# Pre-norm causal attention with memory keys and block-quantised feed-forward

A Trainium2 kernel in Tile, and a series of changes to it. Each change is traced through the code, then its result is given.

The kernel works on four batches of 1024 rows: normalisation, 16-head causal attention over memory plus sequence keys, an output projection with residual, then a second normalisation and a feed-forward layer whose operands are rounded in blocks of 32. For each group of four heads, `run` makes 14 steps of two half-steps; TensorE computes this group's scores and, for the row maxima, those of the next group, VectorE reduces the latter to maxima, ScalarE takes the exponential, and `times_v` follows two steps behind. Most other work is cut into units with a cost and a `ready` test: `begin` emits a unit's first stage, and `tick` emits its later stages a fixed number of half-steps afterwards. In `run`, apart from `urgent`, only the head of `todo` may start, on a budget `share` that grows by `rate` and is capped at 2.5; units not yet begun pass to the next run through `carry`. The kernel is written under `tc.manual_schedule()`, so emission order matters: counters such as `held` and `done` keep writers ahead of readers and tiles within their slots.

## The inputs

The reference program's inputs, by name, type and shape:

~~~text
x: float32 [4, 1024, 256]
ctx_1024: float32 [4, 77, 256]
L0_xattn_Wq: float32 [256, 256]
L0_xattn_Wkv: float32 [256, 512]
L0_xattn_Wout: float32 [256, 256]
L0_xattn_bout: float32 [256]
L0_ffn_w_fc: float32 [1024, 256]
L0_ffn_b_fc: float32 [1024]
L0_ffn_w_proj: float32 [256, 1024]
L0_ffn_b_proj: float32 [256]
~~~

## The kernel

This version passes the check below.

~~~python
from collections import deque
from contextlib import ExitStack
import concourse.bass as bass
import concourse.tile as tile
from concourse import mybir
from concourse._compat import with_exitstack
from concourse.masks import make_identity
F32 = mybir.dt.float32
BF16 = mybir.dt.bfloat16
I32 = mybir.dt.int32
AF = mybir.ActivationFunctionType
ALU = mybir.AluOpType
AX = mybir.AxisListType
PSUM = bass.MemoryType.PSUM
P = 128
HEADS = 16
HD = 16
PAD = 32
HPC = P // HD
MXR = 1
HPG = 4
NG = HEADS // HPG
ICW = 512
EPS = 1e-5
NEG = -1e30
QBLK = 32
MBITS = 3
def merge(*lists):
    items = []
    for n, units in enumerate(lists):
        for i, u in enumerate(units):
            items.append(((i + 0.5) / len(units), n, u))
    items.sort(key=lambda t: t[:2])
    return [u for _, _, u in items]
@with_exitstack
def kernel_body(
    ctx: ExitStack,
    tc: tile.TileContext,
    x: bass.AP,
    mem: bass.AP,
    wq: bass.AP,
    wkv: bass.AP,
    wout: bass.AP,
    bout: bass.AP,
    w_fc: bass.AP,
    b_fc: bass.AP,
    w_proj: bass.AP,
    b_proj: bass.AP,
    out: bass.AP,
):
    nc = tc.nc
    B, N, D = x.shape
    M = mem.shape[1]
    HID = w_fc.shape[0]
    NT = N // P
    TT = B * NT
    KC = D // P
    HC = HID // P
    scale = HD ** -0.5
    xf = x.flatten_outer_dims()
    of = out.flatten_outer_dims()
    const = ctx.enter_context(tc.tile_pool(name="const", bufs=1))
    small = ctx.enter_context(tc.tile_pool(name="small", bufs=4))
    mode = ExitStack()
    mode.enter_context(tc.manual_schedule())
    wq_sb = const.tile([P, KC, D], F32, name="wq_sb")
    wk_sb = const.tile([P, KC, D], F32, name="wk_sb")
    wv = const.tile([P, KC, D], F32, name="wv")
    wo_sb = const.tile([P, KC, D], F32, name="wo_sb")
    for w, src in ((wk_sb, wkv[:, 0:D]), (wq_sb, wq), (wv, wkv[:, D : 2 * D]), (wo_sb, wout)):
        nc.scalar.dma_start(out=w, in_=src.rearrange("(k p) n -> p k n", p=P))
    ident = const.tile([P, P], F32, name="ident")
    make_identity(nc, ident)
    ZW = ICW - P
    tri = const.tile([P, ICW], F32, name="tri")
    nc.gpsimd.memset(tri, 0.0)
    nc.gpsimd.affine_select(
        out=tri[:, ZW:], in_=tri[:, ZW:], compare_op=ALU.is_ge, fill=NEG, base=0,
        pattern=[[-1, P]], channel_multiplier=1,
    )
    ones3 = const.tile([3, P], BF16, name="ones3")
    nc.gpsimd.memset(ones3, 1.0)
    ident4 = ident.rearrange("p (c r) -> p c r", r=PAD)
    negrow = const.tile([P, 1], F32, name="negrow")
    nc.vector.tensor_reduce(negrow, ident4[:, :, MXR], axis=AX.X, op=ALU.add, negate=True)
    identb = const.tile([P, P], BF16, name="identb")
    nc.vector.tensor_copy(identb, ident)
    NBIAS = 2 * D + HID
    bias3 = const.tile([3, NBIAS], BF16, name="bias3")
    B_OUT, B_PROJ, B_FC = 0, D, 2 * D
    def bias_parts(tile_of, lo, srcs):
        n = sum(src.shape[0] for src in srcs)
        braw = tile_of(n)
        at = 0
        for src in srcs:
            nc.scalar.dma_start(
                out=braw[:, at : at + src.shape[0]], in_=src.partition_broadcast(3)
            )
            at += src.shape[0]
        bacc_ = tile_of(n)
        part = tile_of(n).bitcast(BF16)[:, 0:n]
        into = bias3[:, lo : lo + n]
        def emit():
            for r in range(3):
                nc.vector.tensor_copy(part, braw)
                if r == 0:
                    nc.vector.tensor_scalar(bacc_, part, ident[0:3, 0:1], None, ALU.mult)
                else:
                    nc.vector.scalar_tensor_tensor(
                        bacc_ if r < 2 else into, part, ident[0:3, r : r + 1], bacc_,
                        ALU.mult, ALU.add,
                    )
                if r < 2:
                    nc.vector.tensor_sub(braw, braw, part)
        return emit
    wfcT = const.tile([P, KC, HID], BF16, name="wfcT")
    wprT = const.tile([P, HC, D], BF16, name="wprT")
    def stats(src, mv, t):
        st = small.tile([P, 6], F32, name="st")
        nc.vector.bn_stats(st, src)
        nc.vector.bn_aggr(mv[:, t, :], st)
    def inv_std(mv, rstd, t0, t1):
        n = t1 - t0
        v = small.tile([P, n], F32, name="v")
        nc.vector.tensor_scalar(v, mv[:, t0:t1, 1], EPS, None, ALU.add)
        y = small.tile([P, n], F32, name="y")
        nc.vector.tensor_scalar(
            y.bitcast(I32), v.bitcast(I32), -0.5, float(0x5F3759DF), ALU.mult, ALU.add
        )
        e = small.tile([P, n], F32, name="e")
        for step in range(3):
            nc.vector.tensor_mul(e, y, y)
            nc.vector.tensor_mul(e, e, v)
            nc.vector.tensor_scalar(e, e, -0.5, 1.5, ALU.mult, ALU.add)
            nc.vector.tensor_mul(y if step < 2 else rstd[:, t0:t1], y, e)
    def quant_steps(src, n, tag):
        nb = n // QBLK
        amax = small.tile([P, nb], F32, name=f"amax{tag}")
        nc.vector.tensor_reduce(
            amax, src.rearrange("p (n k) -> p n k", k=QBLK), axis=AX.X, op=ALU.max,
            apply_absolute_value=True,
        )
        mag = small.tile([P, nb], F32, name=f"mag{tag}")
        nc.vector.tensor_scalar(
            mag.bitcast(I32), amax.bitcast(I32), 0x7F800000, 0x00400000,
            ALU.bitwise_and, ALU.bitwise_or,
        )
        nc.vector.tensor_scalar(
            mag, mag, 1.5 * 2.0 ** -126, 2.0 ** (23 - MBITS), ALU.max, ALU.mult
        )
        return mag
    def quant_round(src, mag, dst):
        n = src.shape[-1]
        magb = mag.unsqueeze(2).broadcast_to([P, n // QBLK, QBLK])
        src3 = src.rearrange("p (n k) -> p n k", k=QBLK)
        nc.vector.tensor_tensor(src3, src3, magb, ALU.add)
        nc.gpsimd.tensor_tensor(
            dst.rearrange("p (n k) -> p n k", k=QBLK), src3, magb, ALU.subtract
        )
    mv1 = const.tile([P, TT, 2], F32, name="mv1")
    rstd1 = const.tile([P, TT], F32, name="rstd1")
    mv2 = const.tile([P, TT, 2], F32, name="mv2")
    rstd2 = const.tile([P, TT], F32, name="rstd2")
    with ExitStack() as actx:
        ap = lambda name, bufs, **kw: actx.enter_context(tc.tile_pool(name=name, bufs=bufs, **kw))
        keep = ap("keep", 1)
        xtp = ap("xtp", 1)
        xnp = ap("xnp", 2)
        osp = ap("osp", 2)
        opp = ap("opp", 3)
        rbp = ap("rbp", 1)
        X2 = 10
        xrp = ap("xrp", X2)
        HBUF = 4
        hp_ = ap("hp", HBUF)
        ffn = ap("ffn", 2)
        dram = ap("dram", 2, space=bass.MemoryType.DRAM)
        work = ap("work", 4)
        ptp = ap("ptp", 6)
        ps_st = ap("ps_st", 2, space=PSUM)
        ps_av = ap("ps_av", 1, space=PSUM)
        ps_s = ap("ps_s", 3, space=PSUM)
        KEYS = M + N
        NJ = -(-KEYS // P)
        NIC = N // ICW
        VP, VOFF, SUMROW = 2 * HD + 3, (0, 3), (1, PAD - 1)
        vaugs = [keep.tile([P, NJ, HPC * VP], F32, name=f"vaug{i}") for i in range(2)]
        NQK = 4
        qTs = [keep.tile([P, N], F32, name=f"qT{i}") for i in range(NQK)]
        kTs = [keep.tile([P, KEYS], F32, name=f"kT{i}") for i in range(NQK)]
        qk_st = keep.tile([P, KEYS], F32, name="qk_st")
        mxps = [keep.tile([P, 2 * HPG * NT // 2], F32, name=f"mxp{i}") for i in range(2)]
        for i in range(2):
            nc.gpsimd.memset(mxps[i], 0.0)
        for i in range(2):
            nc.gpsimd.memset(qTs[i], 0.0)
        for i in range(2):
            nc.scalar.copy(kTs[i], negrow.broadcast_to([P, KEYS]))
        def clear_units():
            units = [lambda: nc.gpsimd.memset(vaugs[0], 1.0)]
            for i in range(2, NQK):
                units.append(lambda i=i: nc.gpsimd.memset(qTs[i], 0.0))
                units.append(
                    lambda i=i: nc.gpsimd.tensor_copy(kTs[i], negrow.broadcast_to([P, KEYS]))
                )
            return units + [lambda: nc.gpsimd.memset(vaugs[1], 1.0)]
        junk = keep.tile([P, ICW], BF16, name="junk")
        def s_tile(shape, dtype=F32):
            return ps_s.tile(shape, dtype, tag="s", name="s_ps")
        xT, o_pk, sums = {}, {}, {}
        normed = {b: 0 for b in range(B)}
        projected = {b: 0 for b in range(B)}
        HN = NT // 2
        xn = {}
        def cost(us, unit):
            first = unit[0] if isinstance(unit, list) else unit
            first.cost = us
            return unit
        XH = XQ = 4
        held = {"xh": 0, "xq": 0, "hq": 0, "rb": 0}
        def room(tag, bufs):
            return lambda: held[tag] < bufs
        def load_unit(b, half):
            def emit():
                t0 = b * NT + half * HN
                xn[b, half] = xnp.tile([P, HN, D], F32, name="xn")
                for i in range(0, HN, 2):
                    nc.sync.dma_start(
                        out=xn[b, half][:, i : i + 2, :],
                        in_=xf[(t0 + i) * P : (t0 + i + 2) * P, :].rearrange(
                            "(t p) d -> p t d", p=P
                        ),
                    )
            return emit
        def stats_unit(b, part):
            def emit():
                half, i = divmod(part * 2, HN)
                for j in range(i, i + 2):
                    stats(xn[b, half][:, j, :], mv1, b * NT + half * HN + j)
                if i + 2 == HN:
                    inv_std(mv1, rstd1, b * NT + half * HN, b * NT + (half + 1) * HN)
            return cost(1.5, emit)
        def norm_unit(b, it):
            t = b * NT + it
            got = {}
            def scale_rows():
                held["xh"] += 1
                xh = work.tile([P, D], F32, name="xh")
                nc.vector.tensor_scalar(
                    xh, xn[b, it // HN][:, it % HN, :], mv1[:, t, 0:1], rstd1[:, t : t + 1],
                    ALU.subtract, ALU.mult,
                )
                got["xh"] = xh
            def turn():
                if it == 0:
                    assert b == 0 or projected[b - 1] == 2 * KC
                    xT[b] = xtp.tile([P, KC, KEYS], F32, name="xT")
                tp = s_tile([P, KC, P])
                for k in range(KC):
                    nc.tensor.transpose(tp[:, k, :], got["xh"][:, k * P : (k + 1) * P], ident)
                held["xh"] -= 1
                nc.scalar.copy(xT[b][:, :, M + it * P : M + (it + 1) * P], tp)
                normed[b] += 1
            scale_rows.ready = room("xh", XH)
            return cost(0.8, [scale_rows, turn])
        def mem_unit(b):
            got = {}
            def fetch():
                held["xh"] += 1
                got["m"] = work.tile([P, D], F32, name="xh")
                nc.sync.dma_start(out=got["m"][:M, :], in_=mem[b])
            def turn():
                tp = s_tile([P, KC, M])
                for k in range(KC):
                    nc.tensor.transpose(
                        tp[:, k, :], got["m"][:M, k * P : (k + 1) * P], ident[0:M, 0:M]
                    )
                held["xh"] -= 1
                nc.scalar.copy(xT[b][:, :, 0:M], tp)
                normed[b] += 1
            fetch.ready = room("xh", XH)
            return cost(0.5, [fetch, turn])
        def v_unit(b, jt):
            def emit():
                assert normed[b] == NT + 1
                nj = min(P, KEYS - jt * P)
                vp = s_tile([P, D])
                for k in range(KC):
                    nc.tensor.matmul(
                        vp[:nj, :], xT[b][:, k, jt * P : jt * P + nj], wv[:, k, :],
                        start=(k == 0), stop=(k == KC - 1),
                    )
                base = vaugs[b % 2][:nj, jt, :]
                nc.scalar.copy(
                    bass.AP(
                        base.tensor, base.offset,
                        [base.ap[0], [VP, HPC], [VOFF[1], 2], [2, HD]],
                    ),
                    vp[:nj, :].rearrange("p (q e d) -> p q e d", e=2, d=HD),
                )
            return emit
        def qk_unit(hh, which, part):
            def emit():
                b, hi = divmod(hh, KC)
                assert normed[b] == NT + 1
                if which == "q":
                    w, first, total = wq_sb, M, N
                else:
                    w, first, total = wk_sb, 0, KEYS
                lo = part * ICW
                n = min(ICW, total - lo)
                pp = s_tile([P, ICW])
                for k in range(KC):
                    nc.tensor.matmul(
                        pp[:, :n],
                        w[:, k, hi * P : (hi + 1) * P],
                        xT[b][:, k, first + lo : first + lo + n],
                        start=(k == 0),
                        stop=(k == KC - 1),
                    )
                nc.scalar.copy(qk_st[:, lo : lo + n], pp[:, :n])
                projected[b] += lo + n == total
            return cost(1.0, emit)
        def move_unit(hh, which):
            def emit():
                into, n = (qTs, N) if which == "q" else (kTs, KEYS)
                GR = HPG * HD
                for i in range(2):
                    t = into[(hh * 2 + i) % NQK]
                    nc.sync.dma_start(out=t[0:P:2, :], in_=qk_st[i * GR : (i + 1) * GR, 0:n])
                    if which == "q":
                        nc.sync.dma_start(out=t[MXR:P:PAD, :], in_=t[MXR + 2 : P : PAD, :])
            return emit
        def batch_units(b):
            first = [load_unit(b, 0), load_unit(b, 1)]
            units = []
            for half in range(2):
                units += [stats_unit(b, half * HN // 2 + i) for i in range(HN // 2)]
                units += [norm_unit(b, half * HN + i) for i in range(HN)]
            return first, units + [mem_unit(b)]
        def v_units(b):
            return [v_unit(b, jt) for jt in range(NJ)]
        def k_units(hh):
            return [qk_unit(hh, "k", p) for p in range(-(-KEYS // ICW))]
        def q_units(hh):
            return [qk_unit(hh, "q", p) for p in range(NIC)] + [move_unit(hh, "q")]
        def max_pieces():
            pieces = []
            for it in range(NT):
                n = M + (it + 1) * P
                many = -(-n // ICW)
                step = -(-n // (2 * many)) * 2
                cuts = [min(i * step, n) for i in range(many + 1)]
                pieces += [(it, cuts[i], cuts[i + 1], i, many) for i in range(many)]
            return pieces
        mxs = {}
        def max_matmul(kk, piece, c, sp):
            it, lo, hi, _, _ = piece
            rows = slice(c * PAD, (c + 1) * PAD)
            nc.tensor.matmul(
                sp[:, 0 : hi - lo], qTs[kk % NQK][rows, it * P : (it + 1) * P],
                kTs[kk % NQK][rows, lo:hi],
                start=True, stop=True,
            )
        def max_reduce(kk, piece, c, sp):
            it, lo, hi, i, many = piece
            w = hi - lo
            if i == 0:
                before = -3.0e38
            else:
                before = mxs[kk, it, c][:, i - 1 : i]
            if i == many - 1:
                col = (it // 4 * HPG + c) * 4 + it % 4
                into = mxps[kk % 2][:, col : col + 1]
                mask = tri[:, ICW - w : ICW]
            else:
                if i == 0:
                    mxs[kk, it, c] = small.tile([P, 2], F32, name="mx", bufs=8)
                into = mxs[kk, it, c][:, i : i + 1]
                mask = tri[:, 0:w]
            if i == 0 and many > 1:
                nc.vector.tensor_reduce(into, sp[:, 0:w], axis=AX.X, op=ALU.max)
            else:
                nc.vector.tensor_tensor_reduce(
                    junk[:, 0:w], sp[:, 0:w], mask, 1.0, before, ALU.add, ALU.max, into
                )
        def put_max(kk, half):
            mt = small.tile([P, PAD], F32, name="mt")
            nc.vector.transpose(mt, mxps[kk % 2])
            NQ, NI = P // PAD, ICW // P
            md = dram.tile([NQ, 2, HPG, NI, PAD], F32, name="md")
            nc.sync.dma_start(out=md.rearrange("q f c i j -> (q f c i) j"), in_=mt)
            nc.sync.dma_start(
                out=qTs[kk % NQK][MXR:P:PAD, half * ICW : (half + 1) * ICW].rearrange(
                    "c (i q j) -> c i q j", q=NQ, j=PAD
                ),
                in_=md[:, half].rearrange("q c i j -> c i q j"),
            )
        def score_pieces():
            pieces = []
            for ic in range(NIC):
                for t in range(NJ):
                    i0 = max(0, t * P - M, ic * ICW)
                    if i0 < (ic + 1) * ICW:
                        pieces.append((t, ic, i0, (ic + 1) * ICW))
            return pieces
        PIECES = score_pieces()
        LAST = {ic: max(n for n, p in enumerate(PIECES) if p[1] == ic) for ic in range(NIC)}
        pts, av = {}, {}
        def score_matmul(kk, n, c, st, e):
            t, ic, i0, i1 = PIECES[n]
            nj = min(P, KEYS - t * P)
            rows = slice(c * PAD, (c + 1) * PAD)
            nc.tensor.matmul(
                st[:nj, e, : i1 - i0], kTs[kk % NQK][rows, t * P : t * P + nj],
                qTs[kk % NQK][rows, i0:i1],
                start=True, stop=True,
            )
        def score_exp(kk, n, pair, st):
            t, ic, i0, i1 = PIECES[n]
            nj = min(P, KEYS - t * P)
            w = i1 - i0
            pt = ptp.tile([P, 2, ICW], F32, name="pt")
            nc.scalar.activation(pt[:nj, :, :w], st[:nj, :, :w], AF.Exp, scale=scale)
            base = i0 - (t * P - M)
            behind = min(w, nj - 1 - base)
            if behind > 0:
                nc.gpsimd.affine_select(
                    out=pt[:nj, :, :behind], in_=pt[:nj, :, :behind], compare_op=ALU.is_ge,
                    fill=0.0, base=base, pattern=[[0, 2], [1, behind]], channel_multiplier=-1,
                )
            pts[kk, n, pair] = pt
        def times_v(kk, n, part):
            b, g = divmod(kk, NG)
            t, ic, i0, i1 = PIECES[n]
            nj = min(P, KEYS - t * P)
            w = i1 - i0
            cut = w // 4 * 2 if w >= ICW // 2 else w
            lo, hi = (0, cut) if part == 0 else (cut, w)
            if t == 0 and part == 0:
                av[kk, ic] = ps_av.tile([P, ICW], F32, name="av_ps")
            acc = av[kk, ic]
            off = i0 - ic * ICW
            if lo < hi:
                for c in range(HPG):
                    v0 = (g * HPG + c) // 2 * VP + VOFF[c % 2]
                    nc.tensor.matmul(
                        acc[c * PAD : (c + 1) * PAD, off + lo : off + hi],
                        vaugs[b % 2][:nj, t, v0 : v0 + PAD],
                        pts[kk, n, c // 2][:nj, c % 2, lo:hi],
                        start=(t == 0 and part == 0),
                        stop=(n == LAST[ic]),
                        skip_group_check=True,
                    )
            if n == LAST[ic] and part == 1:
                pack(b, ic, g, av.pop((kk, ic)))
        packed = {}
        divided = set()
        def pack(b, ic, g, acc):
            if g == 0:
                o_pk[b, ic] = opp.tile([P, KC, ICW], F32, name="o_pk")
                sums[b, ic] = dram.tile([HEADS, ICW], F32, name="sums")
            hi, h = divmod(g * HPG, HPC)
            o_st = osp.tile([P, ICW], F32, name="o_st")
            nc.scalar.copy(o_st, acc)
            nc.sync.dma_start(
                out=o_pk[b, ic][h * HD : (h + HPG) * HD, hi, :], in_=o_st[0:P:2, :]
            )
            for e in range(2):
                nc.sync.dma_start(
                    out=sums[b, ic][g * HPG + e : (g + 1) * HPG : 2, :],
                    in_=o_st[e * PAD + SUMROW[e] : P : 2 * PAD, :],
                )
            packed[b, ic] = g + 1
        x2 = {}
        done = {"out": 0, "round": 0, "wout": 0, "begun": 0}
        SPH = P // HEADS
        def divide_unit(b, ic):
            got = {}
            def fetch():
                held["rb"] += 1
                got["sm"] = small.tile([P, ICW // SPH], F32, name="sm", bufs=2)
                nc.sync.dma_start(
                    out=got["sm"], in_=sums.pop((b, ic)).rearrange("h (s j) -> (h s) j", s=SPH)
                )
            def invert():
                r = small.tile([P, ICW // SPH], F32, name="r", bufs=2)
                nc.vector.reciprocal(r, got["sm"])
                got["rd"] = dram.tile([HEADS, ICW], F32, name="rd")
                nc.sync.dma_start(out=got["rd"].rearrange("h (s j) -> (h s) j", s=SPH), in_=r)
                got["rb"] = rbp.tile([P, KC, ICW], F32, name="rb")
            def spread(h):
                def emit():
                    for i in range(h, h + 2):
                        nc.sync.dma_start(
                            out=got["rb"][i % HPC * HD : (i % HPC + 1) * HD, i // HPC, :],
                            in_=got["rd"][i, :].partition_broadcast(HD),
                        )
                return emit
            def scale_sums(k):
                def emit():
                    o = o_pk[b, ic][:, k, :]
                    nc.vector.tensor_mul(o, o, got["rb"][:, k, :])
                    if k == KC - 1:
                        divided.add((b, ic))
                        held["rb"] -= 1
                return emit
            fetch.ready = lambda: packed.get((b, ic)) == NG and not held["rb"]
            stages = [fetch, (4, invert)]
            stages += [(LATER if h == 0 else 1, spread(h)) for h in range(0, HEADS, 2)]
            return cost(0.6, stages + [(4, scale_sums(0)), (1, scale_sums(1))])
        def wout_unit(b, it):
            t = b * NT + it
            ic = it * P // ICW
            def fetch():
                x2[t] = xrp.tile([P, D], F32, name="x2")
                nc.sync.dma_start(out=x2[t], in_=xf[t * P : (t + 1) * P, :])
            def project():
                yp = s_tile([P, D])
                for k in range(KC):
                    nc.tensor.matmul(
                        yp, o_pk[b, ic][:, k, it * P % ICW : it * P % ICW + P], wo_sb[:, k, :],
                        start=(k == 0), stop=False,
                    )
                nc.tensor.matmul(yp, ones3, bias3[:, B_OUT : B_OUT + D], start=False, stop=True)
                nc.vector.tensor_add(x2[t], x2[t], yp)
                stats(x2[t], mv2, t)
                done["wout"] += 1
            fetch.ready = lambda: (b, ic) in divided and len(x2) - done["out"] < X2
            return cost(1.8, [fetch, project])
        def wout_units(b, half):
            return [wout_unit(b, half * HN + i) for i in range(HN)]
        xqT, hs, rooted = {}, {}, set()
        def root_unit(b, half):
            def emit():
                inv_std(mv2, rstd2, b * NT + half * HN, b * NT + (half + 1) * HN)
                rooted.add(b * NT // HN + half)
            emit.ready = lambda: done["wout"] >= b * NT + (half + 1) * HN
            return cost(1.5, emit)
        def in_unit(t):
            got = {}
            def quantize():
                done["begun"] += 1
                held["xq"] += 1
                xh = work.tile([P, D], F32, name="xh")
                nc.vector.tensor_scalar(
                    xh, x2[t], mv2[:, t, 0:1], rstd2[:, t : t + 1], ALU.subtract, ALU.mult
                )
                got["xq"] = ffn.tile([P, D], BF16, name="xq", bufs=XQ)
                quant_round(xh, quant_steps(xh, D, "x"), got["xq"])
            def turn():
                tp = s_tile([P, KC, P], BF16)
                for k in range(KC):
                    nc.tensor.transpose(tp[:, k, :], got["xq"][:, k * P : (k + 1) * P], identb)
                held["xq"] -= 1
                xqT[t] = ffn.tile([P, KC, P], BF16, name="xqT", bufs=HBUF + 1)
                nc.scalar.copy(xqT[t], tp)
            quantize.ready = lambda: (
                t // HN in rooted and done["begun"] - len(hs) <= HBUF
                and held["xq"] < XQ and held["xh"] < XH
            )
            return cost(1.6, [quantize, turn])
        def hidden_unit(tiles):
            def emit():
                for t in tiles:
                    hp = ps_st.tile([P, 2, ICW], F32, name="st_ps")
                    for n in range(HID // ICW):
                        for k in range(KC):
                            nc.tensor.matmul(
                                hp[:, n, :], xqT[t][:, k, :],
                                wfcT[:, k, n * ICW : (n + 1) * ICW],
                                start=(k == 0), stop=False,
                            )
                        nc.tensor.matmul(
                            hp[:, n, :], ones3,
                            bias3[:, B_FC + n * ICW : B_FC + (n + 1) * ICW],
                            start=False, stop=True,
                        )
                    hs[t] = hp_.tile([P, HID], F32, name="h")
                    nc.scalar.activation(
                        hs[t], hp.rearrange("p e n -> p (e n)"), AF.Gelu
                    )
            emit.ready = lambda: (
                all(t in xqT for t in tiles) and len(hs) + len(tiles) - done["round"] <= HBUF
            )
            return cost(1.4 * len(tiles), emit)
        def out_unit(t):
            got = {}
            def largest():
                held["hq"] += 1
                got["mag"] = quant_steps(hs[t], HID, "h")
            def rounding():
                got["hq"] = ffn.tile([P, HID], BF16, name="hq")
                quant_round(hs[t], got["mag"], got["hq"])
                done["round"] += 1
            def turn():
                tp = s_tile([P, HC, P], BF16)
                for k in range(HC):
                    nc.tensor.transpose(tp[:, k, :], got["hq"][:, k * P : (k + 1) * P], identb)
                held["hq"] -= 1
                got["hT"] = ffn.tile([P, HC, P], BF16, name="hT")
                nc.scalar.copy(got["hT"], tp)
            def project():
                yp = s_tile([P, D])
                for k in range(HC):
                    nc.tensor.matmul(
                        yp, got["hT"][:, k, :], wprT[:, k, :], start=(k == 0), stop=False
                    )
                nc.tensor.matmul(yp, ones3, bias3[:, B_PROJ : B_PROJ + D], start=False, stop=True)
                nc.vector.tensor_add(x2[t], x2[t], yp)
                nc.sync.dma_start(out=of[t * P : (t + 1) * P, :], in_=x2[t])
                done["out"] += 1
            largest.ready = lambda: t in hs and held["hq"] < 2
            return cost(4.4, [largest, (1, rounding), turn, project])
        def weight_unit(src, into):
            got = {}
            def fetch():
                held["xq"] += 1
                got["w"] = xrp.tile([P, D], F32, name="x2")
                nc.sync.dma_start(out=got["w"], in_=src)
            def quantize():
                got["wb"] = ffn.tile([P, D], BF16, name="xq", bufs=XQ)
                quant_round(got["w"], quant_steps(got["w"], D, "x"), got["wb"])
            def turn():
                tp = s_tile([P, KC, P], BF16)
                for k in range(KC):
                    nc.tensor.transpose(tp[:, k, :], got["wb"][:, k * P : (k + 1) * P], identb)
                held["xq"] -= 1
                nc.scalar.copy(into, tp)
            fetch.ready = room("xq", XQ)
            return cost(1.6, [fetch, quantize, turn])
        w_units = [
            weight_unit(w_fc[r * P : (r + 1) * P, :], wfcT[:, :, r * P : (r + 1) * P])
            for r in range(HID // P)
        ]
        w_units += [
            weight_unit(
                w_proj[r * P : (r + 1) * P, q * D : (q + 1) * D],
                wprT[:, q * KC : (q + 1) * KC, r * P : (r + 1) * P],
            )
            for r in range(D // P) for q in range(HID // D)
        ]
        MAXP = max_pieces()
        assert len(MAXP) == len(PIECES)
        STEPS = len(PIECES)
        HALF_AT = max(n for n, p in enumerate(MAXP) if p[0] < ICW // P)
        LAG = 2
        late = deque()
        LATER = 3
        clock = [0]
        pending = []
        carry = []
        urgent = []
        def begin(unit):
            stages = unit if isinstance(unit, list) else [unit]
            stages[0]()
            at = clock[0]
            for stage in stages[1:]:
                delay, stage = stage if isinstance(stage, tuple) else (LATER, stage)
                at += delay
                pending.append((at, stage))
        def tick():
            clock[0] += 1
            due = [p for p in pending if p[0] <= clock[0]]
            pending[:] = [p for p in pending if p[0] > clock[0]]
            for _, stage in sorted(due, key=lambda p: p[0]):
                stage()
        def first_step(n):
            st = ps_st.tile([P, 2, ICW], F32, name="st_ps")
            tops = [s_tile([P, ICW]), s_tile([P, ICW]), st[:, 0, :], st[:, 1, :]]
            for c, sp in enumerate(tops):
                max_matmul(0, MAXP[n], c, sp)
            for c, sp in enumerate(tops):
                max_reduce(0, MAXP[n], c, sp)
        def half_step(kk, n, pair):
            other = 1 - pair
            tops, st = [], None
            has_max, has_main = kk + 1 < B * NG, kk >= 0
            if has_main:
                st = ps_st.tile([P, 2, ICW], F32, name="st_ps")
            for e in range(2):
                if has_max:
                    tops.append(s_tile([P, ICW]))
                    max_matmul(kk + 1, MAXP[n], pair * 2 + e, tops[e])
                if has_main:
                    score_matmul(kk, n, other * 2 + e, st, e)
            for e, sp in enumerate(tops):
                max_reduce(kk + 1, MAXP[n], pair * 2 + e, sp)
            if has_main:
                score_exp(kk, n, other, st)
        def run(kk, extras):
            extras = carry + list(extras)
            carry.clear()
            todo = deque(extras)
            first = lambda u: u[0] if isinstance(u, list) else u
            price = lambda u: getattr(first(u), "cost", 0.2)
            ready = lambda u: getattr(first(u), "ready", lambda: True)()
            rate = sum(price(u) for u in extras) / (2 * STEPS - 2)
            share = 0.0
            for n in range(STEPS):
                for pair in range(2):
                    if kk >= 0:
                        half_step(kk, n, pair)
                    elif pair == 0:
                        first_step(n)
                    if len(late) > LAG - 1:
                        k2, n2 = late[0]
                        times_v(k2, n2, pair)
                        if pair:
                            late.popleft()
                    if n == 1 and pair == 0 and kk >= 0:
                        put_max(kk, 1)
                    if n == HALF_AT + 2 and pair == 0 and kk + 1 < B * NG:
                        put_max(kk + 1, 0)
                    tick()
                    share = min(share + rate, 2.5)
                    if urgent and ready(urgent[0]):
                        begin(urgent.pop(0))
                    while todo and share > 0 and ready(todo[0]):
                        u = todo.popleft()
                        share -= price(u)
                        begin(u)
                if kk >= 0:
                    late.append((kk, n))
            carry.extend(todo)
        last = B * NG - 1
        pairs = B * NG // 2
        def bias_tile(n):
            return ptp.tile([P, 2, ICW], F32, name="pt").rearrange("p e n -> p (e n)")[0:3, 0:n]
        biases = [
            bias_parts(bias_tile, B_OUT, [bout, b_proj]), bias_parts(bias_tile, B_FC, [b_fc]),
        ]
        loads, units = batch_units(0)
        for u in loads + units:
            for stage in u if isinstance(u, list) else [u]:
                stage()
        for u in k_units(0) + [move_unit(0, "k")] + q_units(0) + biases:
            u()
        run(-1, clear_units()[:1] + k_units(1) + v_units(0) + clear_units()[1:])
        for kk in range(last + 1):
            b, g = divmod(kk, NG)
            f = b - 1
            extras, qs, loads, norms = [], [], [], []
            if kk % 2 == 0:
                if kk // 2 + 1 < pairs:
                    extras.append(move_unit(kk // 2 + 1, "k"))
                    qs = q_units(kk // 2 + 1)
            if g == 0 and b + 1 < B:
                loads, norms = batch_units(b + 1)
            vs = v_units(b + 1) if b + 1 < B else []
            if g == NG - 1:
                urgent += [divide_unit(b, 0), divide_unit(b, 1)]
            if f >= 0:
                T = range(f * NT, (f + 1) * NT)
                if g == 0:
                    extras += loads + wout_units(f, 0) + qs + [root_unit(f, 0)]
                    extras += merge(norms, wout_units(f, 1)) if norms else wout_units(f, 1)
                    extras += [root_unit(f, 1)]
                elif g == 1:
                    extras += [in_unit(t) for t in T[:HN]] + [hidden_unit(T[:HN])]
                    extras += [out_unit(T[0])] + [in_unit(t) for t in T[HN:]]
                elif g == 2:
                    extras += merge(vs[:5], [out_unit(t) for t in T[1:HN]]) + qs
                    extras += [hidden_unit(T[HN:])]
                else:
                    extras += merge(vs[5:], [out_unit(t) for t in T[HN:]])
            else:
                n = -(-len(w_units) // NG)
                side = w_units[g * n : (g + 1) * n]
                if g == 0:
                    extras += loads + side[:2] + qs + norms + side[2:]
                else:
                    extras += side[:2] + qs + side[2:]
                    extras += vs[:5] if g == 2 else vs[5:] if g == 3 else []
            if kk % 2 == 1:
                if (kk + 3) // 2 < pairs:
                    extras += k_units((kk + 3) // 2)
            if kk == last:
                extras += wout_units(b, 0) + [root_unit(b, 0)]
            run(kk, extras)
        while late:
            k2, n2 = late.popleft()
            times_v(k2, n2, 0)
            times_v(k2, n2, 1)
        T = range((B - 1) * NT, B * NT)
        todo = urgent + carry
        chain = lambda ts: [f for t in ts for f in (in_unit(t), hidden_unit([t]), out_unit(t))]
        todo += merge(chain(T[:HN]), wout_units(B - 1, 1)) + [root_unit(B - 1, 1)]
        todo += chain(T[HN:])
        while todo or pending:
            tick()
            for u in list(todo):
                if getattr(u[0] if isinstance(u, list) else u, "ready", lambda: True)():
                    todo.remove(u)
                    begin(u)
                    break
    mode.close()
_INS = [
    "x", "ctx_1024", "L0_xattn_Wq", "L0_xattn_Wkv", "L0_xattn_Wout", "L0_xattn_bout",
    "L0_ffn_w_fc", "L0_ffn_b_fc", "L0_ffn_w_proj", "L0_ffn_b_proj",
]
_OUTS = [((4, 1024, 256), "float32")]
def kernel(**inputs):
    import numpy as _np
    import concourse.bacc as _bacc
    import concourse.tile as _tile
    from concourse import mybir as _mybir
    from concourse.bass_utils import run_bass_kernel_spmd as _run
    nc = _bacc.Bacc("TRN2", target_bir_lowering=False, num_devices=1)
    arrays, args = {}, []
    for name in _INS:
        a = _np.ascontiguousarray(inputs[name])
        arrays[f"in_{name}_dram"] = a
        args.append(nc.dram_tensor(f"in_{name}_dram", a.shape, _mybir.dt.from_np(a.dtype), kind="ExternalInput").ap())
    for i, (shape, dtype) in enumerate(_OUTS):
        dt = _mybir.dt.from_np(_np.dtype(dtype))
        args.append(nc.dram_tensor(f"out_{i}_dram", shape, dt, kind="ExternalOutput").ap())
    with _tile.TileContext(nc) as tc:
        kernel_body(tc, *args)
    r = _run(nc, [arrays], core_ids=[0])
    got = tuple(r.results[0][f"out_{i}_dram"] for i in range(len(_OUTS)))
    return got[0]
~~~

## The check

Each version is built for the chip and then run in the instruction-level simulator with its race detector on. The run must end, and the outputs must be finite and agree with the reference within bounds. A version can fail by a data race (a PSUM bank conflict among them), a semaphore race, a deadlock, NaN or inf, wrong values, a read of memory that it has not written, or a refusal by the build. The simulator fills memory that was never written with NaN and refuses most reads of bytes that still belong to an earlier tile. Tile gives a tile its slot at its first write; tiles of one tag take their slots in the order in which the code first writes them, while other ready work may be reordered; a deadlock over slots is found when the kernel is built.

## Change 1, to the kernel above

~~~diff
--- before.py
+++ after.py
@@ -597,7 +597,6 @@
                 tp = s_tile([P, HC, P], BF16)
                 for k in range(HC):
                     nc.tensor.transpose(tp[:, k, :], got["hq"][:, k * P : (k + 1) * P], identb)
-                held["hq"] -= 1
                 got["hT"] = ffn.tile([P, HC, P], BF16, name="hT")
                 nc.scalar.copy(got["hT"], tp)
             def project():
@@ -610,12 +609,11 @@
                 nc.vector.tensor_add(x2[t], x2[t], yp)
                 nc.sync.dma_start(out=of[t * P : (t + 1) * P, :], in_=x2[t])
                 done["out"] += 1
-            largest.ready = lambda: t in hs and held["hq"] < 2
+            largest.ready = lambda: t in hs
             return cost(4.4, [largest, (1, rounding), turn, project])
         def weight_unit(src, into):
             got = {}
             def fetch():
-                held["xq"] += 1
                 got["w"] = xrp.tile([P, D], F32, name="x2")
                 nc.sync.dma_start(out=got["w"], in_=src)
             def quantize():
@@ -650,7 +648,6 @@
         clock = [0]
         pending = []
         carry = []
-        urgent = []
         def begin(unit):
             stages = unit if isinstance(unit, list) else [unit]
             stages[0]()
@@ -714,8 +711,6 @@
                         put_max(kk + 1, 0)
                     tick()
                     share = min(share + rate, 2.5)
-                    if urgent and ready(urgent[0]):
-                        begin(urgent.pop(0))
                     while todo and share > 0 and ready(todo[0]):
                         u = todo.popleft()
                         share -= price(u)
@@ -748,8 +743,8 @@
             if g == 0 and b + 1 < B:
                 loads, norms = batch_units(b + 1)
             vs = v_units(b + 1) if b + 1 < B else []
-            if g == NG - 1:
-                urgent += [divide_unit(b, 0), divide_unit(b, 1)]
+            if f >= 0 and g == 0:
+                extras.append(divide_unit(f, 1))
             if f >= 0:
                 T = range(f * NT, (f + 1) * NT)
                 if g == 0:
@@ -775,15 +770,16 @@
             if kk % 2 == 1:
                 if (kk + 3) // 2 < pairs:
                     extras += k_units((kk + 3) // 2)
-            if kk == last:
-                extras += wout_units(b, 0) + [root_unit(b, 0)]
+            if g == NG - 1:
+                extras.append(divide_unit(b, 0))
             run(kk, extras)
         while late:
             k2, n2 = late.popleft()
             times_v(k2, n2, 0)
             times_v(k2, n2, 1)
         T = range((B - 1) * NT, B * NT)
-        todo = urgent + carry
+        todo = list(carry) + wout_units(B - 1, 0) + [root_unit(B - 1, 0)]
+        todo.insert(0, divide_unit(B - 1, 1))
         chain = lambda ts: [f for t in ts for f in (in_unit(t), hidden_unit([t]), out_unit(t))]
         todo += merge(chain(T[:HN]), wout_units(B - 1, 1)) + [root_unit(B - 1, 1)]
         todo += chain(T[HN:])
~~~

The change drops the `held["hq"]` gate and `weight_unit`'s `held["xq"]` increment, removes `urgent`, queues each `divide_unit` through `extras` or the tail, and moves the last batch's first-half `wout_units` there. Two things are to be checked: whether `wout_units` release an `o_pk` slot before `pack` needs it, and whether `hq` and `xq` tiles awaiting their transposes never outnumber their slots.

`opp` has three `o_pk` slots. With half-steps numbered 0 to 27, `pack` first writes `o_pk[b + 1, 1]` at half-step 3 of the `g == 1` run, reusing the slot of `o_pk[b, 0]`. `divide_unit(b, 0)` ends the `g == 3` queue, whose cost is spread over 26 half-steps, so it begins at 24 or 25. Its delays sum to 19, ending at 15 or 16 of the `g == 0` run. `divide_unit(f, 1)` then passes, and four `wout_units` of 1.8 follow at a rate of 0.78 or more. The last `project` falls by half-step 24, seven before that `pack`.

An `hq` waits from `rounding`, one tick after its start, to `turn` at four. Within one run, three starts within two half-steps need 8.8 from 2.5 plus two rates, a rate above 3.15; any three successive runs together queue at most 33.7 + 25.8 + 22.2 = 81.7, and 81.7 / 26 = 3.14. In the tail each `out_unit` follows its own `hidden_unit`, one per tick.

In `run`, `hidden_unit` needs `xqT` of all four preceding `in_unit`s, and the tail starts one unit per tick against a wait of three, so at most `XQ` = 4 wait. Weight units run at 0.85 or less; within one run, five in three half-steps would need 6.4 against 4.2.

Verdict: it passes the check.

Result: the version passed the check.

## Change 2, to the kernel above

~~~diff
--- before.py
+++ after.py
@@ -503,9 +503,8 @@
                     nc.vector.tensor_mul(o, o, got["rb"][:, k, :])
                     if k == KC - 1:
                         divided.add((b, ic))
-                        held["rb"] -= 1
                 return emit
-            fetch.ready = lambda: packed.get((b, ic)) == NG and not held["rb"]
+            fetch.ready = lambda: packed.get((b, ic)) == NG
             stages = [fetch, (4, invert)]
             stages += [(LATER if h == 0 else 1, spread(h)) for h in range(0, HEADS, 2)]
             return cost(0.6, stages + [(4, scale_sums(0)), (1, scale_sums(1))])
~~~

The change lets `divide_unit`'s `fetch` start once `packed` reaches `NG`, without testing `held["rb"]`, and removes the decrement of that count in `scale_sums`. Two things are to be checked: whether the last `scale_sums` of one `divide_unit` is emitted before the next one's `spread` first writes the single `rb` slot, and whether the two slots each of `sm` and `r` suffice for the units in flight.

In run 4b + 3, piece 4 passes `times_v` at half-step 13 (of 0 to 27). `packed[b, 0]` reaches `NG` there and `urgent` starts `divide_unit(b, 0)`. Its delays are 4, 3, seven times 1, 4 and 1: the first `spread` comes 7 half-steps after `fetch`, the last `scale_sums` 19 after, at half-step 4 of the next run. Piece 13 is packed at half-step 3 of that run, which starts `divide_unit(b, 1)`; its first `spread` comes at half-step 10. For the last batch the second unit starts in the first tail pass, half-step 28 counted on, so its `spread` is at 35 and the older `scale_sums` at 32. `rbp.tile` in `invert` claims no slot until `spread` writes it. Every `rb` is thus read for the last time before the next is written.

`sm` is written by `fetch` and last read by `invert` four half-steps later, while the two `fetch` stages stand 18 or 15 half-steps apart. `r` is written and sent out within one `invert`. One slot of each is busy at a time. `held["rb"]` only rises now, and no line tests it.

Verdict: it passes the check.

Result: the version passed the check.

## Change 3, to the kernel above

~~~diff
--- before.py
+++ after.py
@@ -597,7 +597,6 @@
                 tp = s_tile([P, HC, P], BF16)
                 for k in range(HC):
                     nc.tensor.transpose(tp[:, k, :], got["hq"][:, k * P : (k + 1) * P], identb)
-                held["hq"] -= 1
                 got["hT"] = ffn.tile([P, HC, P], BF16, name="hT")
                 nc.scalar.copy(got["hT"], tp)
             def project():
@@ -610,12 +609,11 @@
                 nc.vector.tensor_add(x2[t], x2[t], yp)
                 nc.sync.dma_start(out=of[t * P : (t + 1) * P, :], in_=x2[t])
                 done["out"] += 1
-            largest.ready = lambda: t in hs and held["hq"] < 2
+            largest.ready = lambda: t in hs
             return cost(4.4, [largest, (1, rounding), turn, project])
         def weight_unit(src, into):
             got = {}
             def fetch():
-                held["xq"] += 1
                 got["w"] = xrp.tile([P, D], F32, name="x2")
                 nc.sync.dma_start(out=got["w"], in_=src)
             def quantize():
~~~

The change makes `largest` ready as soon as `t in hs`, removes the decrement of `held["hq"]`, and removes the `held["xq"]` increment in `weight_unit` while its decrement stays. Two things are to be checked: whether each third `hq` is first written after the `turn` of the first, and whether no more than `XQ` `xq` tiles from `weight_unit` and `in_unit` await their `turn`.

`hq` has the pool's two slots. `rounding` writes it one tick after `largest`, and `turn` reads it four ticks after. A third `hq` comes too early only if three `out_unit`s start within two half-steps. Two of them spend 8.8, while `share` is capped at 2.5 and gains `rate` per half-step, so within one run `rate` would have to exceed 3.15, a queue cost of 82. Any three successive runs together queue at most the 33.1 + 25.8 + 22.2 = 81.1 of `g` = 0, 1 and 2. In the tail one unit starts per tick and every `out_unit` follows its own `hidden_unit`, so the third starts at least four ticks after the first. The slot is free each time.

`held["xq"]` now sinks by one per `weight_unit`, so both tests of it always pass. A weight's `xq` waits three half-steps. Within one run, five starts in three half-steps need more than 6.4 of `share`, and batch 0's highest rate, 22.1 / 26 = 0.85, allows 4.2. `in_unit`s come in fours before a `hidden_unit` that needs `xqT` of all four, set in `turn`; the tail starts at most three in three ticks. `XQ` = 4 covers both kinds.

Verdict: it passes the check.

Result: the version passed the check.

## Change 4, on top of change 1

~~~diff
--- before.py
+++ after.py
@@ -597,6 +597,7 @@
                 tp = s_tile([P, HC, P], BF16)
                 for k in range(HC):
                     nc.tensor.transpose(tp[:, k, :], got["hq"][:, k * P : (k + 1) * P], identb)
+                held["hq"] -= 1
                 got["hT"] = ffn.tile([P, HC, P], BF16, name="hT")
                 nc.scalar.copy(got["hT"], tp)
             def project():
@@ -609,11 +610,12 @@
                 nc.vector.tensor_add(x2[t], x2[t], yp)
                 nc.sync.dma_start(out=of[t * P : (t + 1) * P, :], in_=x2[t])
                 done["out"] += 1
-            largest.ready = lambda: t in hs
+            largest.ready = lambda: t in hs and held["hq"] < 2
             return cost(4.4, [largest, (1, rounding), turn, project])
         def weight_unit(src, into):
             got = {}
             def fetch():
+                held["xq"] += 1
                 got["w"] = xrp.tile([P, D], F32, name="x2")
                 nc.sync.dma_start(out=got["w"], in_=src)
             def quantize():
~~~

The change puts back the `held["hq"]` test in `largest.ready` with its decrement in `turn`, and the `held["xq"]` increment in `weight_unit`'s `fetch`. Two things are to be checked: whether every increment of `held["hq"]` and `held["xq"]` meets one decrement so that both gates reopen, and whether units queued behind a waiting head of `todo` are emitted before `max_matmul` and `pack` depend on them.

`largest` adds one to `held["hq"]` and `turn` of the same `out_unit` takes it off four ticks later. `weight_unit` adds in `fetch` and subtracts in `turn`; `in_unit` adds in `quantize` and subtracts in `turn`. Every later stage sits in `pending` and is emitted by the clock without any test, so each gate reopens after a fixed number of ticks.

The first waiting head is `divide_unit(f, 1)`, held by `held["rb"]` until `divide_unit(f, 0)` ends. The latter begins at half-step 24 or 25 of the `g == 3` run and takes 19, so the head waits until 15 or 16. `move_unit(..., "k")` stands before it and is already out. The slowest rate behind it is at `kk` = 12, 20.4 / 26 = 0.785. From a `share` of 2.5 at half-step 16, the four `wout_unit`s begin at 16, 16, 19 and 21, and the last `project` comes at 24. The two `q` parts begin at 23 and 25, and `move_unit(7, "q")` at 26. `max_matmul` for group 14 first reads that `qT` at half-step 0 of run 13, and `pack` needs the old `o_pk` slot at half-step 3 of it. The next head to wait, the first of `wout_units(f, 1)`, may push `k_units` into the following run, where `carry` keeps them ahead of their `move_unit`.

Verdict: it passes the check.

Result: the version passed the check.

## Change 5, on top of change 4

~~~diff
--- before.py
+++ after.py
@@ -478,7 +478,6 @@
         def divide_unit(b, ic):
             got = {}
             def fetch():
-                held["rb"] += 1
                 got["sm"] = small.tile([P, ICW // SPH], F32, name="sm", bufs=2)
                 nc.sync.dma_start(
                     out=got["sm"], in_=sums.pop((b, ic)).rearrange("h (s j) -> (h s) j", s=SPH)
@@ -503,9 +502,8 @@
                     nc.vector.tensor_mul(o, o, got["rb"][:, k, :])
                     if k == KC - 1:
                         divided.add((b, ic))
-                        held["rb"] -= 1
                 return emit
-            fetch.ready = lambda: packed.get((b, ic)) == NG and not held["rb"]
+            fetch.ready = lambda: packed.get((b, ic)) == NG
             stages = [fetch, (4, invert)]
             stages += [(LATER if h == 0 else 1, spread(h)) for h in range(0, HEADS, 2)]
             return cost(0.6, stages + [(4, scale_sums(0)), (1, scale_sums(1))])
@@ -541,7 +539,6 @@
             got = {}
             def quantize():
                 done["begun"] += 1
-                held["xq"] += 1
                 xh = work.tile([P, D], F32, name="xh")
                 nc.vector.tensor_scalar(
                     xh, x2[t], mv2[:, t, 0:1], rstd2[:, t : t + 1], ALU.subtract, ALU.mult
~~~

The change removes the `held["rb"]` count and its test from `divide_unit`, and the `held["xq"]` increment from `in_unit`'s `quantize`, whose `turn` still decrements it. Two things are to be checked: whether no more than `XQ` `xq` tiles await their `turn`, and whether one `divide_unit` emits its last `scale_sums` before the next one's `spread` first writes the single `rb` slot.

`in_unit`'s `turn` now only lowers `held["xq"]`, so that test always passes. In `run`, four `in_unit`s precede a `hidden_unit` that needs `xqT` of all four, and the tail starts one unit per tick against a wait of three. At most `XQ` = 4 tiles wait, so the `xq` slots hold.

`divide_unit(1, 0)` ends the queue of `kk` = 7, cost 22, and begins at half-step 25. Counting on, its `spread`s fall at 32 to 39 and its last `scale_sums` at 44. `divide_unit(1, 1)` needs only `packed`, complete at 31, so its first `spread` falls at 38. That sync DMA needs the single `rb` slot. `tc.manual_schedule()` keeps each engine's instructions in emission order, so the older unit's `spread(14)`, emitted at 39 on the same engine, stands behind it. `scale_sums(1)` needs those heads, 14 and 15, and only it frees the slot: the circle is closed.

VectorE stops at `scale_sums(1)`. The next half-step's two `max_reduce` calls never run and keep two `s` slots; the following half-step takes the third, and its second `max_matmul` finds none.

Verdict: it deadlocks.

Result: the version deadlocked.

~~~text
DeadlockException: Deadlock detected!
Tile rb_5690 (needed by I-5746, InstDMACopy from kernel.py::494) is waiting for a slot of tag 'rb' (without tag= or offset=, a tile's tag is its name) of pool 'rbp' (bufs=1); all of that tag's slots are held by rb_5562.
Tile s_ps_5892 (needed by I-5893, InstMatmult from kernel.py::360) is waiting for a slot of tag 's' of pool 'ps_s' (bufs=3); all of that tag's slots are held by s_ps_5870, s_ps_5873, s_ps_5889.
If the tiles on a line above must be live at the same time, raise bufs= for their tag or give some of them another tag.
  line 813, in kernel: with _tile.TileContext(nc) as tc:
~~~
